# A change to a kernel

A Trainium2 kernel in raw Bass. Each change is traced through the code before it is run; then its result is given, and at the end why.

## The kernel

This version passes the check below. Parts that the changes do not touch are left out, as marked.

~~~python
import concourse.bass as bass
from concourse import mybir
import math
from contextlib import ExitStack
fp32 = mybir.dt.float32
fp16 = mybir.dt.float16
bf16 = mybir.dt.bfloat16
u32 = mybir.dt.uint32
i32 = mybir.dt.int32
ALU = mybir.AluOpType
ACT = mybir.ActivationFunctionType
AX = mybir.AxisListType
P = 128
H, DH = 16, 16
TOP_K = 2
LN_EPS = 1e-5
SIGMOID_ONE = 17.5
class Batch:
    def __init__(self, turn, offset, batches, unroll=2):
        self.turn, self.offset, self.batches, self.unroll = turn, offset, batches, unroll
        self.number = turn * unroll + offset
        self.slot = offset % 2
        self.slot4 = offset % 4
        self.slot8 = offset % 8
    def before(self, n):
        return Batch(self.turn, self.offset - n, self.batches, self.unroll)
    def exists(self):
        return not isinstance(self.number, int) or 0 <= self.number < self.batches
def after(engine, signal, batch, each=1, nth=None):
    if batch.exists():
        nth = each if nth is None else nth
        engine.wait_ge(signal, batch.turn * (batch.unroll * each) + batch.offset * each + nth)
def landed(engine, signals, batch, each=16):
    if batch.exists():
        n = len(signals)
        engine.wait_ge(signals[batch.offset % n],
                       batch.turn * (batch.unroll // n * each) + (batch.offset // n + 1) * each)
def after_up_to(engine, signal, batch, each=1):
    if isinstance(batch.number, int) and batch.number >= batch.batches:
        engine.wait_ge(signal, batch.batches * each)
    else:
# ... lines 42 to 47 stand in the diff
    return Batch(pair.turn, 2 * pair.offset + j, 2 * pair.batches, 2 * pair.unroll)
def after_first(engine, *events):
    for signal, batch in events:
# ... lines 51 to 53 left out
def xattn_moe_kernel(nc, x, ctx_t, wq_t, wq_b, wk_t, wk_b, wv_t, wv_b, wo_t, wo_b,
                     gate_w, gate_b, shared_gu, shared_d, experts_gu, experts_d, out):
    TOKENS, D = x.shape
    BATCHES = TOKENS // P
    E = gate_w.shape[1]
    I = shared_d.shape[0]
# ... lines 60 to 66 stand in the diff
    PART_TILES = tuple(TOP_K * n + E for n in COUNT)
    TILE0 = (0, PART_TILES[0])
    TILES = sum(PART_TILES)
    TC = tuple(-(-n // P) for n in PART_TILES)
    TURN = 8
    TURN0 = (0, PART_TILES[0] // TURN)
    TURNS = (PART_TILES[0] // TURN, PART_TILES[1] // TURN + 1)
    assert all(n % TURN == 0 for n in PART_TILES) and SPLIT % 4 == 0
    assert E & (E - 1) == 0, "an expert's digit has whole bits"
    LAG = 3
# ... lines 77 to 83 stand in the diff
    SLOTS = H // 2
# ... lines 85 to 91 stand in the diff
        for i in range(DRAIN + EARLY // 2):
            step(Batch(0, i, BATCHES, 8))
            if i >= DRAIN:
                for n in range(2 * (i - DRAIN), 2 * (i - DRAIN) + 2):
                    tile_step(Batch(0, n, TILES, TURN))
    def for_experts_and_last(tile_step, last_step):
# ... lines 98 to 111 stand in the diff
        def sb(name, shape, dt=fp32):
            return stack.enter_context(nc.sbuf_tensor(name, shape, dt))
        def pb(name, shape, dt=fp32):
            return stack.enter_context(nc.psum_tensor(name, shape, dt))
        def sem(name):
            return stack.enter_context(nc.semaphore(name))
# ... lines 118 to 131 left out
        attn_bias = sb("attn_bias", [P, D])
# ... lines 133 to 138 left out
        row_iota = sb("row_iota", [P, 1])
        row_mod4 = sb("row_mod4", [P, 1])
        ident = sb("ident", [P, P])
# ... lines 142 to 145 left out
        region_start = sb("region_start", [P, PARTS, E])
        slot_all = sb("slot_all", [P, BATCHES, TOP_K])
        expert_all = sb("expert_all", [P, BATCHES, TOP_K])
        kept = sb("kept", [P, BATCHES, 5])
        gate_all = kept[:, :, 0:TOP_K]
        seen = [sb(f"seen{n}", [P, E], bf16) for n in range(PARTS)]
# ... lines 152 to 158 stand in the diff
        xn_t = two("xn_t", [P, DC, QUAD])
        qk_hi = [sb(f"qk_hi{n}", [P, QUAD], fp16) for n in range(4)]
        qk_lo = [sb(f"qk_lo{n}", [P, QUAD], fp16) for n in range(4)]
        q_room, k_room = two("q_room", [P, SLOTS * QUAD // 2]), two("k_room", [P, SLOTS * QUAD // 2])
        q_t = [room[:].bitcast(fp16).rearrange("p (j t) -> p j t", j=SLOTS) for room in q_room]
        k_t = [room[:].bitcast(fp16).rearrange("p (j t) -> p j t", j=SLOTS) for room in k_room]
        stats1, stats2 = two("stats1", [P, 6]), two("stats2", [P, 6])
# ... lines 166 to 172 left out
        probs = two("probs", [P, 4, HC, P])
        o_un = two("o_un", [P, HC, P])
        o_rec = two("o_rec", [P, HC, 4])
# ... lines 176 to 182 stand in the diff
        top_i = two("top_i", [P, 8], u32)
        chosen = two("chosen", [P, TOP_K, E])
        chosen_bf = two("chosen_bf", [P, E], bf16)
        rank = two("rank", [P, E])
        rank2 = two("rank2", [P, TOP_K, E])
        slot_int = [sb(f"slot_int{n}", [P, TOP_K], u32) for n in range(4)]
# ... lines 189 to 209 stand in the diff
            tiles = [room[:, first + k * width:first + (k + 1) * width] for k in range(n)]
            return tiles if len(shape) == 2 else [a.rearrange("p (c t) -> p c t", c=shape[1]) for a in tiles]
        xe = x_sb
        xe_t = [room[:, :, 2 * P:3 * P] for room in xn_t]
        te, ge = ([room[:, n, 3 * P:3 * P + I] for room in xn_t] for n in range(2))
# ... lines 215 to 225 stand in the diff
        xn3_t = [room[:, :, 0:2 * P] for room in xn_t]
        both = x_res
        ps_s = pb("ps_s", [P, 4, 512])
        b4, b5, b6, b7 = (pb(f"b{n}", [P, 512]) for n in (4, 5, 6, 7))
# ... lines 230 to 242 left out
        pe_y = b4[:, 0:D]
        pe_sh = b5[:, :]
        pe_gsh = b6[:, :]
# ... lines 246 to 252 stand in the diff
        zeroed = sem("zeroed")
        stood = [sem(f"stood{n}") for n in range(2)]
        sent = [sem(f"sent{n}") for n in range(2)]
        x_in = [sem(f"x_in{n}") for n in range(8)]
        halves_out = [sem(f"halves_out{n}") for n in range(4)]
        qk_in = [[sem(f"qk_in{n}_{m}") for m in range(2)] for n in range(4)]
        x1_out = [sem(f"x1_out{n}") for n in range(2)]
        c_in = [sem(f"c_in{n}") for n in range(2)]
        names = """stats1_done mv1_done ve1_done rstd1_done xn_done x_res_done
            xn_turned xnt_kept proj_made hi_done lo_done v_made v_done
            scores_made max_taken max_hi_done max_lo_done max_turned max_kept shifted_made
            probs_done pv_made pv_kept o_turned rec_done o_done
# ... lines 265 to 282 stand in the diff
        def pair_rows(dram, q):
            return dram[bass.ds(q.number * (2 * P), 2 * P), :].rearrange("(j p) d -> p j d", j=2)
        def of_batch(batch, n):
            return kept[:, bass.ds(batch.number, 1), n:n + 1].rearrange("p a b -> p (a b)")
# ... lines 287 to 290 left out
        @block.sync
# ... lines 292 to 298 stand in the diff
                             ).then_inc(c_in[q.slot], 16)
            load_x(Batch(0, 0, BATCHES))
            sp.dma_start(wk_sb[:], chunked(wk_t)).then_inc(wk_in, 16)
# ... lines 302 to 334 left out
            def step(i):
                job, w, n = i.before(3), i.before(LEAD + 2), i.before(-3)
                if n.exists():
                    after(sp, S["x_res_done"], n.before(8))
                    after(sp, S["xn_done"], n.before(8))
                    load_x(n)
                if i.slot4 == 3 and i.before(-1).exists():
                    after(sp, S["v_made"], i.before(4))
                    load_ctx(quad_of(i.before(-1)))
                if 0 <= i.number - 7 < FILLS:
                    sp.wait_ge(consts, 3)
                    fill(0, E * (i.number - 7) // FILLS, E * (i.number - 6) // FILLS)
                if i.number >= 32 and i.number % 4 == 0 and (i.number - 32) // 4 < E:
                    fill(1, (i.number - 32) // 4, (i.number - 32) // 4 + 1)
                    load_expert((i.number - 32) // 4)
                if w.exists():
                    after(sp, S["x1_done"], w)
                    sp.dma_start(rows(x1_dram, w), x1[w.slot][:]).then_inc(x1_out[w.slot], 16)
                if job.exists():
                    keep_halves(job)
                if i.number == DRAIN - 1:
                    sp.wait_ge(S["x_res_done"], BATCHES)
                    sp.wait_ge(S["xn_done"], BATCHES)
                    for n in range(len(xe)):
                        load_tile(Batch(0, n, TILES, TURN))
            first_rows = []
            def load_tile(i):
                part = int(i.number >= PART_TILES[0])
                n = i.number - TILE0[part]
                if n == 0:
                    for k in range(TOP_K):
                        sp.wait_ge(sent[k], 16 * (FIRST[part] + COUNT[part]))
                    sp.wait_ge(S["tables_kept"], 2 * part + 1)
                if n % 4 == 0:
# ... lines 369 to 378 stand in the diff
                    for n in range(2):
# ... lines 380 to 390 stand in the diff
            def last_step(i):
# ... lines 392 to 397 stand in the diff
            for_attention(step, tile_step)
            for_experts_and_last(tile_step, last_step)
            for n in range(2):
                sp.wait_ge(total_out[n], PAIRS // 2 * 16)
        @block.gpsimd
        def _(pool):
            g = nc.gpsimd
            g.iota(col_iota[:], pattern=[[1, P]], base=0, channel_multiplier=0,
                   allow_small_or_imprecise_dtypes=True)
            g.iota(row_int[:], pattern=[[0, 1]], base=0, channel_multiplier=1)
            g.memset(minus_half[:], -0.5).then_inc(consts, 1)
            for n in range(PARTS):
                g.iota(region_start[:, n, :], pattern=[[REGION[n], E]], base=0, channel_multiplier=0,
                       allow_small_or_imprecise_dtypes=True)
# ... lines 412 to 430 left out
            def scatter_free(b, k):
# ... lines 432 to 447 stand in the diff
                n, r, w, k, q = i.before(-1), i.before(5), i.before(LEAD + 2), i.before(LEAD + 4), i.before(LEAD + 5)
                for m in range(2):
                    if q.exists():
                        scatter_free(q, m)
                        stand(q, m)
                        scatter(q, m)
                if r.exists():
                    if isinstance(i.number, int) and r.number == 0:
# ... lines 456 to 462 stand in the diff
                if k.exists():
                    after(pool, S["rank_made"], k)
                    after(pool, S["seen_done"], k.before(1))
                    counts = seen[part_of(k)]
                    g.tensor_tensor(counts[:], counts[:], chosen_bf[k.slot][:],
# ... lines 468 to 508 stand in the diff
            def copy(dst, src):
                return a.activation(dst, src, ACT.Copy)
            act.wait_ge(setup_v, 1)
            def step(i):
# ... lines 513 to 571 left out
            def tile_step(i):
# ... lines 573 to 580 stand in the diff
                    copy(xe_t[i.slot][:], pe_xe[i.slot]).then_inc(S["xe_kept"], 1)
                if t.exists():
                    after(act, S["ge_made"], t)
                    after(act, S["ge_done"], t.before(2))
                    a.activation(te[t.slot][:], pe_gu[t.slot][:, 0:P], ACT.Tanh, scale=0.5
                                 ).then_inc(S["te_done"], 1)
            def last_step(i):
                t = i.before(1)
                if i.number == 0:
                    act.wait_ge(S["gate_done"], 5)
                if i.exists():
                    landed(act, x1_in, i)
                    after(act, S["xn3_turned"], i.before(2))
                    for j in range(2):
                        b = of_pair(i, j)
                        m = a.activation(xn3[i.slot][:, j, :], x1_back[i.slot4][:, j, :], ACT.Identity,
                                         bias=of_batch(b, 2), scale=of_batch(b, 3))
                    m.then_inc(S["xn3_done"], 1)
                    after(act, S["part_done"], i.before(4))
                    for j in range(2):
                        b = of_pair(i, j)
                        m = a.activation(both[b.slot8][:], x1_back[i.slot4][:, j, :], ACT.Identity,
                                         bias=of_batch(b, 2), scale=of_batch(b, 4))
                    m.then_inc(S["both_done"], 1)
                if t.exists():
                    after(act, S["gsh_made"], t)
                    after(act, S["gsh_done"], t.before(2))
                    a.activation(tsh[t.slot][:], pe_gsh[:, 0:2 * P], ACT.Tanh, scale=0.5
                                 ).then_inc(S["tsh_done"], 1)
                if i.exists():
                    after(act, S["xn3_turned"], i)
                    after(act, S["gsh_made"], i.before(2))
                    copy(xn3_t[i.slot], pe_xn3).then_inc(S["xn3_kept"], 1)
# ... lines 614 to 616 left out
        def _(dve):
# ... lines 618 to 637 left out
            def moments(b, stats, mv, ready, done, free):
# ... lines 639 to 641 left out
                v.bn_aggr(mv[b.slot][:, 0:2], stats[b.slot][:]).then_inc(S[done], 1)
            def with_eps(b, mv, ve, ready, done, free):
                after(dve, S[ready], b)
                after(dve, S[free], b.before(2))
# ... lines 646 to 659 stand in the diff
            for c in range(HC):
# ... lines 661 to 663 left out
            def step(i):
                n, job, s, o = i.before(-1), i.before(2), i.before(LEAD), i.before(LEAD + 1)
                w, p, k = i.before(LEAD + 2), i.before(LEAD + 3), i.before(LEAD + 4)
                def maxima(pair):
                    after(dve, S["scores_made"], s, 2, pair // 2 + 1)
                    after(dve, S["max_lo_done"], s.before(2))
                    v.tensor_reduce(neg_max[s.slot][:, pair:pair + 2, :],
                                    ps_s[:, pair:pair + 2, :].rearrange("p r (c t) -> p r c t", c=HC),
                                    axis=AX.X, op=ALU.max, negate=True).then_inc(S["max_taken"], 1)
# ... lines 673 to 679 left out
                if s.exists():
                    after(dve, S["max_hi_done"], s)
                    v.tensor_tensor(max_parts[s.slot][:, :, HC:2 * HC], neg_max[s.slot][:],
                                    max_parts[s.slot][:, :, 0:HC], ALU.subtract).then_inc(S["max_lo_done"], 1)
                if w.exists():
# ... lines 685 to 687 left out
                    landed(dve, x1_out, w.before(2))
# ... lines 689 to 695 stand in the diff
                if n.exists():
# ... lines 697 to 725 left out
                    v.tensor_tensor(rank[k.slot][:], ps_rank, region_start[:, part_of(k), :], ALU.add).then_inc(S["rank_done"], 1)
# ... lines 727 to 762 left out
                if p.exists():
# ... lines 764 to 773 left out
                    v.tensor_tensor(chosen_bf[p.slot][:], chosen[p.slot][:, 0, :], chosen[p.slot][:, 1, :],
                                    ALU.add).then_inc(S["chosen_bf_done"], 1)
                if job.exists():
# ... lines 777 to 779 left out
                    v.scalar_tensor_tensor(qk_lo[kind][:], ps_proj, qk_bias[:, kind:kind + 1], qk_hi[kind][:],
# ... lines 781 to 793 stand in the diff
                else:
                    dve.wait_ge(S["table"], g * TABLE_STEPS + n)
# ... lines 796 to 805 left out
                elif n == 5:
                    v.tensor_scalar_add(final[g][:], tiles_end[g][:], -1.0)
                    v.tensor_scalar(full[g][:], rows_of[g][:], float(P), None, ALU.is_ge)
                    m = v.tensor_scalar_add(last_tile[g][:], tiles_end[g][:, E - 1:E], -1.0)
# ... lines 810 to 815 stand in the diff
                elif n == 9:
# ... lines 817 to 822 left out
                elif n == 12:
# ... lines 824 to 829 stand in the diff
                    m = v.tensor_tensor(sums[g][:, 1, :], tile_iota[g][:], sums[g][:, 1, :], ALU.subtract)
# ... lines 831 to 855 stand in the diff
                    else:
                        m = v.scalar_tensor_tensor(into[:, :, w], before[:, :, w], float(E), digit, ALU.mult, ALU.add)
                m.then_inc(S["packed_done"], 1)
# ... lines 859 to 868 stand in the diff
                    k = DIGITS + 1 - n
                    dve.wait_ge(S["packed_done"], begun + n - 1)
                    put_digit(g, k, packed[g][k % 2], None if k == DIGITS - 1 else packed[g][(k + 1) % 2])
                elif n == DIGITS + 2:
# ... lines 873 to 878 stand in the diff
                    v.scalar_tensor_tensor(kept[:, :, 2], kept[:, :, 2], -1.0, kept[:, :, 3], ALU.mult, ALU.mult)
                    v.tensor_scalar_add(kept[:, :, 4], kept[:, :, 3], 1.0).then_inc(S["norm_ready"], 1)
                if n == 1:
                    dve.wait_ge(S["gate_exp"], BATCHES)
                    dve.wait_ge(S["norm_ready"], 1)
                    v.tensor_scalar_add(gate_all, gate_all, 1.0).then_inc(S["gate_done"], 1)
# ... lines 885 to 889 left out
                    v.tensor_tensor(gate_sum[:], gate_all[:, :, 0], gate_all[:, :, 1], ALU.add).then_inc(S["gate_done"], 1)
# ... lines 891 to 898 left out
            def stage(i):
                if i.number in TILE0:
                    dve.wait_ge(S["tables_kept"], 2 * TILE0.index(i.number) + 2)
                place = i.offset % TURN
# ... lines 903 to 908 left out
                v.tensor_copy(now_gu[i.slot4].rearrange("p c n -> p (c n)"),
                              eg_sb[:, bass.ds(e, 1), :, :].rearrange("p a c n -> p (a c n)"))
# ... lines 911 to 933 stand in the diff
            def last_step(i):
                t, d = i.before(1), i.before(2)
# ... lines 936 to 945 stand in the diff
                    after(dve, S["tsh_done"], t)
                    after(dve, S["hsh_done"], t.before(2))
                    v.scalar_tensor_tensor(gsh[t.slot][:], tsh[t.slot][:], 1.0, pe_gsh[:, 0:2 * P],
                                           ALU.add, ALU.mult).then_inc(S["gsh_done"], 1)
                if d.exists():
# ... lines 951 to 958 stand in the diff
                    after(dve, S["gsh_done"], t)
                    after(dve, S["shared_made"], t.before(2))
                    v.scalar_tensor_tensor(hsh_t[t.slot][:], gsh[t.slot][:], 0.5, pe_gsh[:, 2 * P:4 * P],
                                           ALU.mult, ALU.mult).then_inc(S["hsh_done"], 1)
# ... lines 963 to 972 left out
        def _(pe):
            t = nc.tensor
            t_ = nc.tensor.transpose
            def mm(dst, left, right, first=True, last=True, shared=False):
                return t.matmul(dst, left, right, start=first, stop=last, skip_group_check=shared)
# ... lines 978 to 985 left out
            def step(i):
# ... lines 987 to 1098 left out
                               c == 0, c == DC - 1)
                    m.then_inc(S["v_made"], 1)
# ... lines 1101 to 1112 stand in the diff
                    pe.wait_ge(w_in2, (2 * E + 2) * 16)
                    pe.wait_ge(S["probs_done"], 2 * BATCHES)
                if i.number == EARLY:
                    pe.wait_ge(S["seen_done"], BATCHES)
                    pe.wait_ge(S["rank_done"], BATCHES)
                    pe.wait_ge(S["biased_done"], BATCHES)
# ... lines 1119 to 1124 stand in the diff
                    mm(pe_y, he_t[d.slot][:], now_d[d.number % 6]).then_inc(S["ye_made"], 1)
# ... lines 1126 to 1169 left out
def kernel(**inputs):
# ... lines 1171 to 1175 left out
    rows = lambda n: a[n].reshape(1, -1)
    turned = lambda n: np.ascontiguousarray(a[n].T)
    D = x.shape[-1]
# ... lines 1179 to 1200 left out
~~~

## The check

Each version is built for the chip and then run in the instruction-level simulator with its race detector on. The run must end, and the outputs must be finite and agree with the reference within bounds. A version can fail by a data race, a semaphore race, a deadlock, NaN or inf, wrong values, a read of memory that it has not written, or a refusal by the build. The simulator fills memory that was never written with NaN and refuses most reads of bytes that still belong to an earlier tile.

## Change 1, to the kernel above

~~~diff
--- before.py
+++ after.py
@@ -42,6 +42,8 @@
         after(engine, signal, batch, each)
 def quad_of(batch):
     return Batch(batch.turn, batch.offset // 4, batch.batches // 4, batch.unroll // 4)
+def four_of(tile):
+    return Batch(0, tile.number // 4, tile.batches // 4, 2)
 def pair_of(batch):
     return Batch(batch.turn, batch.offset // 2, batch.batches // 2, batch.unroll // 2)
 def of_pair(pair, j):
@@ -60,7 +62,7 @@
     DC = D // P
     HC = 4
     PARTS = 2
-    SPLIT = 104
+    SPLIT = 96
     FIRST = (0, SPLIT)
     COUNT = (SPLIT, BATCHES - SPLIT)
     REGION = tuple(n * P for n in COUNT)
@@ -77,7 +79,7 @@
     DIGITS = TURN // 2
     DIGIT_BITS = (E - 1).bit_length()
     FILLS = 4
-    TABLE_STEPS = 20
+    TABLE_STEPS = 16
     COLUMN_STEPS = 16
     QUAD = 4 * P
     LEAD = 8
@@ -85,7 +87,9 @@
     PAIRS = BATCHES // 2
     DRAIN = BATCHES + LEAD
     EARLY = 10
-    LAST0 = PART_TILES[0] + LAG + 2
+    LAST0 = PART_TILES[0] + LAG + 3
+    HELD = 2
+    WIDE = D + 2
     def part_of(batch):
         return int(batch.number >= SPLIT)
     def for_attention(step, tile_step):
@@ -98,14 +102,14 @@
         taken = 0
         for n in range(EARLY, TILES + LAG + 1):
             tile_step(Batch(0, n, TILES, TURN))
-            due = max(0, n + 1 - LAST0) * (SPLIT // 2) // (TILES + LAG + 1 - LAST0)
+            due = max(0, n + 1 - LAST0) * (SPLIT // 2 - HELD) // (TILES + LAG + 1 - LAST0)
             for q in range(taken, due):
                 last_step(Batch(0, q, PAIRS, 4))
             taken = due
         for q in range(taken, PAIRS + 4):
             last_step(Batch(0, q, PAIRS, 4))
-    xs_dram = [nc.dram_tensor(f"expert_in{n}", [E * REGION[n], D], fp32).ap() for n in range(PARTS)]
-    ys_dram = [nc.dram_tensor(f"expert_out{n}", [PART_TILES[n] * P, D], fp32).ap() for n in range(PARTS)]
+    xs_dram = [nc.dram_tensor(f"expert_in{n}", [E * REGION[n], WIDE], fp32).ap() for n in range(PARTS)]
+    ys_dram = nc.dram_tensor("expert_out", [TOP_K * TOKENS + (TILES + TOP_K) * P, D], fp32).ap()
     x1_dram = nc.dram_tensor("after_attention", [TOKENS, D], fp32).ap()
     halves_dram = nc.dram_tensor("halves", [2, 4, 3, P, QUAD], fp16).ap()
     with ExitStack() as stack:
@@ -152,7 +156,8 @@
         def two(name, shape, dt=fp32):
             return [sb(f"{name}{n}", shape, dt) for n in range(2)]
         spare_pool, spare_dve = two("spare_pool", [P, 1]), two("spare_dve", [P, 1])
-        x_sb = [sb(f"x_sb{n}", [P, D]) for n in range(8)]
+        x_all = sb("x_all", [P, 8, WIDE])
+        x_sb = [x_all[:, n, :] for n in range(8)]
         x_res = [sb(f"x_res{n}", [P, D]) for n in range(8)]
         xn = two("xn", [P, D])
         c_t = two("c_t", [P, DC, QUAD])
@@ -176,7 +181,7 @@
         o_sb = two("o_sb", [P, D])
         o_t = two("o_t", [P, DC, P])
         x1 = two("x1", [P, D])
-        xn2 = [sb(f"xn2_{n}", [P, D]) for n in range(4)]
+        xn2 = [sb(f"xn2_{n}", [P, WIDE]) for n in range(4)]
         xn2_t = two("xn2_t", [P, DC, P])
         key = two("key", [P, E])
         top_v = two("top_v", [P, 8])
@@ -189,21 +194,20 @@
         rows_of, tiles, tiles_end, final, full, back = (
             two(name, [P, E]) for name in ("rows_of", "tiles", "tiles_end", "final", "full", "back"))
         count_int, tiles_int = two("count_int", [P, E], i32), two("tiles_int", [P, E], i32)
-        edge, jump = two("edge", [P, 2, E + 1]), two("jump", [P, 2, E + 1])
-        out_shift = two("out_shift", [P, E + 1])
-        shift_part = [sb(f"shift_part{n}", [P, COUNT[n] * TOP_K]) for n in range(PARTS)]
-        shifted = [sb(f"shifted{n}", [P, COUNT[n] * TOP_K]) for n in range(PARTS)]
         ones_e = sb("ones_e", [P, E])
         last_tile = two("last_tile", [P, 1])
         tile_iota = [sb(f"tile_iota{n}", [P, TC[n]]) for n in range(PARTS)]
         per_tile = [sb(f"per_tile{n}", [P, 3, TC[n], E]) for n in range(PARTS)]
         sums = [sb(f"sums{n}", [P, 3, TC[n]]) for n in range(PARTS)]
-        table_col = [sb(f"table_col{n}", [P, 2, TC[n]]) for n in range(PARTS)]
+        table_col = [sb(f"table_col{n}", [P, 3, TC[n]]) for n in range(PARTS)]
         turn_tab = sb("turn_tab", [1, 2 * sum(TURNS)], i32)
         packed = [[sb(f"packed{g}_{n}", [1, TURNS[g], 2]) for n in range(2)] for g in range(PARTS)]
-        expert_row = sb("expert_row", [1, TURN * (sum(TURNS) + 2)])
+        expert_row = sb("expert_row", [P, TURN * (sum(TURNS) + 2)])
         row_tab = [sb(f"row_tab{n}", [1, TC[n] * P], i32) for n in range(PARTS)]
-        zeros = sb("zeros", [P, D])
+        zeros = sb("zeros", [P, WIDE])
+        dest = two("dest", [P, 4], u32)
+        place = two("place", [P, 4])
+        aside = sb("aside", [P, TILES])
         gate_sum = sb("gate_sum", [P, BATCHES])
         def carved(room, first, n, shape=(P, D)):
             width = math.prod(shape[1:])
@@ -215,11 +219,10 @@
         he_t = carved(k_room[0], 0, 2, (P, I))
         now_gu = carved(probs[0][:].rearrange("p r c t -> p (r c t)"), 0, 4, (P, DC, 2 * I))
         now_d = carved(v_room, 10 * D, 6)
-        ye = carved(k_room[0], 2 * I, 4)
+        ye = carved(probs[1][:].rearrange("p r c t -> p (r c t)"), 0, 8)
         tsh, gsh, hsh_t = (carved(v_room, 4 * n * I, 2, (P, 2 * I)) for n in range(3))
-        out_row = sb("out_row", [P, BATCHES * TOP_K], u32)
         pair = (P, 2, D)
-        first, second = carved(q_room[0], 0, 8), carved(q_room[1], 0, 8)
+        y_back = [two_rows for room in q_room for two_rows in carved(room, 0, 2, (P, 2, TOP_K * D))]
         xn3, part = carved(k_room[1], 0, 2, pair), carved(k_room[1], 4 * D, 2, pair)
         total = carved(v_room, 12 * I, 2, pair)
         x1_back = [half for room in c_t for half in carved(room[:].rearrange("p c t -> p (c t)"), 0, 2, pair)]
@@ -246,7 +249,8 @@
         pe_xn3 = b7[:, :].rearrange("p (c t) -> p c t", c=DC)
         ps_count = b7[:, 2 * E:3 * E]
         ps_rows = [b4[0:1, 0:TC[0] * P], b7[0:1, 0:TC[1] * P]]
-        ps_experts = [b4[0:1, 2 * P:2 * P + TC[0] * P], b7[0:1, 2 * P:2 * P + TC[1] * P]]
+        ps_experts = [b4[:, 2 * P:2 * P + TC[0] * P], b7[:, 2 * P:2 * P + TC[1] * P]]
+        ps_repeated = [b4[:, 0:TC[0] * P], b7[:, 3 * P:3 * P + TC[1] * P]]
         wk_in, wq_in, wv_in, w_in, w_in2 = (sem(n) for n in ("wk_in", "wq_in", "wv_in", "w_in", "w_in2"))
         consts, setup_v, setup_p, setup_pe, setup_done = (
             sem(n) for n in ("consts", "setup_v", "setup_p", "setup_pe", "setup_done"))
@@ -265,18 +269,18 @@
             ot_made ot_kept wo_made x1_done stats2_done mv2_done ve2_done rstd2_done xn2_done
             x2_turned x2_kept logits_made biased_done key_done topv_done topi_done expert_done
             chosen_done chosen_bf_done gate_exp norm_kept rank_made seen_done
-            rank_done rank2_done slotf_done slot_done
-            norm_ready counted packed_done table tables_turned tables_kept shift_done gate_done
-            xe_turned xe_kept staged ge_made te_done ge_done he_done ye_made ye_done
+            rank_done rank2_done slotf_done slot_done labelled
+            norm_ready counted packed_done table tables_turned tables_kept gate_done
+            xe_turned xe_kept staged ge_made te_done ge_done he_done ye_made ye_done which_done place_done dest_done aside_done
             centred_done xn3_done both_done xn3_turned xn3_kept gsh_made tsh_done gsh_done hsh_done
             shared_made part_done part2_done
             total_done""".split()
         S = {n: sem(n) for n in names}
         xe_in = [sem(f"xe_in{n}") for n in range(8)]
-        ye_out = [sem(f"ye_out{n}") for n in range(4)]
+        ye_out = [sem(f"ye_out{n}") for n in range(8)]
         total_out = [sem(f"total_out{n}") for n in range(2)]
         x1_in = [sem(f"x1_in{n}") for n in range(4)]
-        first_in, second_in = ([sem(f"{name}{n}") for n in range(8)] for name in ("first_in", "second_in"))
+        y_in = [sem(f"y_in{n}") for n in range(4)]
         block = stack.enter_context(nc.Block())
         def rows(dram, batch):
             return dram[bass.ds(batch.number * P, P), :]
@@ -292,7 +296,7 @@
         def _(sp):
             chunked = lambda w: w.rearrange("(c p) n -> p c n", p=P)
             def load_x(n):
-                sp.dma_start(x_sb[n.slot8][:], rows(x, n)).then_inc(x_in[n.slot8], 16)
+                sp.dma_start(x_sb[n.slot8][:, 0:D], rows(x, n)).then_inc(x_in[n.slot8], 16)
             def load_ctx(q):
                 tokens = bass.ds(q.number * QUAD, QUAD)
                 sp.dma_start(c_t[q.slot][:], ctx_t[:, tokens].rearrange("(c p) t -> p c t", p=P)
@@ -369,10 +373,11 @@
                     first_rows[:] = read_registers(mybir.EngineType.SP, row_tab[part][0:1, n:n + 4],
                                                    E * REGION[part] - P)
                 after(sp, S["xe_turned"], i.before(8))
+                after(sp, S["place_done"], four_of(i.before(8)))
                 sp.dma_start(xe[i.slot8][:], xs_dram[part][bass.ds(first_rows[n % 4], P), :]
                              ).then_inc(xe_in[i.slot8], 16)
             def tile_step(i):
-                ahead, y = i.before(-8), i.before(LAG + 1)
+                ahead = i.before(-8)
                 if ahead.exists():
                     load_tile(ahead)
                 if i.number == LAST0 - 8:
@@ -380,11 +385,15 @@
                         sp.wait_ge(x1_out[n], BATCHES // 2 * 16)
                     for n in range(2):
                         load_x1(Batch(0, n, PAIRS, 4))
-                if y.exists():
-                    part = int(y.number >= PART_TILES[0])
-                    row = (y.number - TILE0[part]) * P
-                    after(sp, S["ye_done"], y)
-                    sp.dma_start(ys_dram[part][row:row + P, :], ye[y.slot4][:]).then_inc(ye_out[y.slot4], 16)
+            def load_y(q):
+                if 2 * q.number in FIRST:
+                    part = FIRST.index(2 * q.number)
+                    for n in range(8):
+                        sp.wait_ge(ye_out[n], (TILE0[part] + PART_TILES[part]) // 8 * 16)
+                after(sp, S["part2_done"], q.before(4))
+                sp.dma_start(y_back[q.slot4],
+                             ys_dram[bass.ds(q.number * (4 * P), 4 * P), :].rearrange("(j p k) d -> p j (k d)", j=2, k=TOP_K)
+                             ).then_inc(y_in[q.slot4], 16)
             def load_x1(q):
                 after(sp, S["both_done"], q.before(4))
                 sp.dma_start(x1_back[q.slot4], pair_rows(x1_dram, q)).then_inc(x1_in[q.slot4], 16)
@@ -392,6 +401,8 @@
                 ahead, o = i.before(-2), i.before(3)
                 if ahead.exists():
                     load_x1(ahead)
+                if i.exists():
+                    load_y(i)
                 if o.exists():
                     after(sp, S["total_done"], o)
                     sp.dma_start(pair_rows(out, o), total[o.slot]).then_inc(total_out[o.slot], 16)
@@ -432,16 +443,31 @@
                 if k == 0 and b.number in FIRST:
                     pool.wait_ge(zeroed, 16 * E * (part_of(b) + 1))
                 after(pool, S["slot_done"], b)
+                after(pool, S["labelled"], b)
                 after(pool, sent[k], b.before(1), 16)
             def scatter(b, k):
                 g.indirect_dma_start(
                     xs_dram[part_of(b)][:, :], bass.IndirectOffsetOnAxis(ap=slot_int[b.slot4][:, k:k + 1], axis=0),
                     xn2[b.slot4][:], None).then_inc(sent[k], 16)
+            def label(b):
+                after(pool, S["xn2_done"], b)
+                g.iota(xn2[b.slot4][:, D:D + 1], pattern=[[0, 1]], base=TOP_K * P * b.number, channel_multiplier=TOP_K,
+                       allow_small_or_imprecise_dtypes=True)
+                after(pool, S["expert_done"], b)
+                g.tensor_copy(xn2[b.slot4][:, D + 1:D + 2],
+                              expert_all[:, bass.ds(b.number, 1), 0:1].rearrange("p a b -> p (a b)")
+                              ).then_inc(S["labelled"], 1)
             norm_pow(Batch(0, 0, BATCHES), ve1, mv1, S["ve1_done"], S["xn_done"], S["rstd1_done"])
             for n in range(PARTS):
                 g.iota(tile_iota[n][:], pattern=[[P, TC[n]]], base=0, channel_multiplier=1,
                        allow_small_or_imprecise_dtypes=True)
-            g.memset(zeros[:], 0.0)
+            g.memset(zeros[:, 0:D], 0.0)
+            g.iota(zeros[:, D:D + 1], pattern=[[0, 1]], base=TOP_K * TOKENS + TILES * P, channel_multiplier=TOP_K,
+                   allow_small_or_imprecise_dtypes=True)
+            for n in range(PARTS):
+                g.iota(aside[:, TILE0[n]:TILE0[n] + PART_TILES[n]], pattern=[[P, PART_TILES[n]]],
+                       base=TOP_K * TOKENS + TILE0[n] * P, channel_multiplier=1, allow_small_or_imprecise_dtypes=True)
+            g.memset(zeros[:, D + 1:D + 2], 0.0)
             g.memset(expert_row[:], 0.0)
             g.memset(ones_e[:], 1.0).then_inc(consts, 1)
             def step(i):
@@ -456,7 +482,7 @@
                         pool.wait_ge(setup_done, 1)
                     landed(pool, x_in, r)
                     after(pool, S["x1_done"], r.before(8))
-                    g.tensor_tensor(x_res[r.slot8][:], x_sb[r.slot8][:], attn_bias[:],
+                    g.tensor_tensor(x_res[r.slot8][:], x_sb[r.slot8][:, 0:D], attn_bias[:],
                                     ALU.add).then_inc(S["x_res_done"], 1)
                 if n.exists():
                     norm_pow(n, ve1, mv1, S["ve1_done"], S["xn_done"], S["rstd1_done"])
@@ -468,41 +494,21 @@
                                     ALU.add).then_inc(S["seen_done"], 1)
                 if w.exists():
                     norm_pow(w, ve2, mv2, S["ve2_done"], S["norm_kept"], S["rstd2_done"])
-            def place_rows(part):
-                pool.wait_ge(S["table"], TABLE_STEPS * (part + 1))
-                pool.wait_ge(S["slot_done"], FIRST[part] + COUNT[part])
-                begun = part * (4 * E + 2)
-                own = slice(FIRST[part], FIRST[part] + COUNT[part])
-                slots = slot_all[:, own, :].rearrange("p b k -> p (b k)")
-                g.tensor_copy(shifted[part][:], slots).then_inc(S["shift_done"], 1)
-                for n in range(2 * E):
-                    at = (slice(None), n % 2, slice(n // 2, n // 2 + 1))
-                    pool.wait_ge(S["shift_done"], begun + 2 * n + 1)
-                    g.tensor_scalar(shift_part[part][:], slots, edge[part][at], jump[part][at], ALU.is_ge, ALU.mult
-                                    ).then_inc(S["shift_done"], 1)
-                    pool.wait_ge(S["shift_done"], begun + 2 * n + 2)
-                    g.tensor_tensor(shifted[part][:], shifted[part][:], shift_part[part][:], ALU.add
-                                    ).then_inc(S["shift_done"], 1)
-                pool.wait_ge(S["shift_done"], begun + 4 * E + 1)
-                g.tensor_copy(out_row[:, FIRST[part] * TOP_K:(FIRST[part] + COUNT[part]) * TOP_K], shifted[part][:]
-                              ).then_inc(S["shift_done"], 1)
-            def gather(i):
-                part = part_of(i)
-                if i.number in FIRST:
-                    pool.wait_ge(S["shift_done"], (part + 1) * (4 * E + 2))
-                    for n in range(4):
-                        pool.wait_ge(ye_out[n], (TILE0[part] + PART_TILES[part]) // 4 * 16)
-                after(pool, S["part2_done"], pair_of(i.before(8)))
-                for k, (dst, signal) in enumerate(((first, first_in), (second, second_in))):
-                    column = i.number * TOP_K + k
-                    g.indirect_dma_start(dst[i.slot8], None, ys_dram[part][:, :], bass.IndirectOffsetOnAxis(
-                        ap=out_row[:, column:column + 1], axis=0)).then_inc(signal[i.slot8], 16)
-            for i in range(BATCHES + LEAD + 5):
-                step(Batch(0, i, BATCHES, 8))
-            for part in range(PARTS):
-                place_rows(part)
-            for n in range(BATCHES):
-                gather(Batch(0, n, BATCHES, 8))
+                if k.exists():
+                    label(k)
+            def tile_step(i):
+                d = i.before(LAG)
+                if d.exists():
+                    after(pool, S["dest_done"], four_of(d))
+                    after(pool, S["ye_done"], d)
+                    g.indirect_dma_start(
+                        ys_dram[:, :], bass.IndirectOffsetOnAxis(
+                            ap=dest[four_of(d).slot][:, d.slot4:d.slot4 + 1], axis=0),
+                        ye[d.slot8], None).then_inc(ye_out[d.slot8], 16)
+            def last_step(i):
+                pass
+            for_attention(step, tile_step)
+            for_experts_and_last(tile_step, last_step)
         @block.scalar
         def _(act):
             a = nc.scalar
@@ -573,8 +579,8 @@
                 t, d = i.before(1), i.before(LAG)
                 if d.exists():
                     after(act, S["ye_made"], d)
-                    landed(act, ye_out, d.before(4))
-                    copy(ye[d.slot4][:], pe_y).then_inc(S["ye_done"], 1)
+                    landed(act, ye_out, d.before(8))
+                    copy(ye[d.slot8], pe_y).then_inc(S["ye_done"], 1)
                 if i.exists():
                     after(act, S["xe_turned"], i)
                     after(act, S["ge_made"], i.before(2))
@@ -646,14 +652,14 @@
                 v.tensor_scalar_add(ve[b.slot][:], mv[b.slot][:, 1:2], LN_EPS).then_inc(S[done], 1)
             def normalise(b, source, target, mv, ready, done):
                 after(dve, ready, b)
-                v.tensor_scalar(target[b.offset % len(target)][:], source[b.offset % len(source)][:], mv[b.slot][:, 0:1],
+                v.tensor_scalar(target[b.offset % len(target)][:, 0:D], source[b.offset % len(source)][:, 0:D], mv[b.slot][:, 0:1],
                                 mv[b.slot][:, 2:3], ALU.subtract, ALU.mult).then_inc(done, 1)
             def normalise_x(b):
                 after(dve, S["xn_turned"], b.before(2))
                 normalise(b, x_sb, xn, mv1, S["rstd1_done"], S["xn_done"])
             first_batch = Batch(0, 0, BATCHES)
             landed(dve, x_in, first_batch)
-            v.bn_stats(stats1[0][:], x_sb[0][:]).then_inc(S["stats1_done"], 1)
+            v.bn_stats(stats1[0][:], x_sb[0][:, 0:D]).then_inc(S["stats1_done"], 1)
             moments(first_batch, stats1, mv1, "stats1_done", "mv1_done", "xn_done")
             with_eps(first_batch, mv1, ve1, "mv1_done", "ve1_done", "rstd1_done")
             dve.wait_ge(setup_v, 2)
@@ -689,7 +695,7 @@
                     v.tensor_tensor(x1[w.slot][:], ps_wo, x_res[w.slot8][:], ALU.add).then_inc(S["x1_done"], 1)
                 if n.exists():
                     landed(dve, x_in, n)
-                    v.bn_stats(stats1[n.slot][:], x_sb[n.slot8][:]).then_inc(S["stats1_done"], 1)
+                    v.bn_stats(stats1[n.slot][:], x_sb[n.slot8][:, 0:D]).then_inc(S["stats1_done"], 1)
                 if w.exists():
                     after(dve, S["x1_done"], w)
                     v.bn_stats(stats2[w.slot][:], x1[w.slot][:]).then_inc(S["stats2_done"], 1)
@@ -781,13 +787,12 @@
                                            ALU.add, ALU.subtract).then_inc(S["lo_done"], 1)
                 if k.exists() and 0 <= 2 * (k.number - SPLIT - 1) < TABLE_STEPS:
                     table_step(0, 2 * (k.number - SPLIT - 1) + 1)
-                if 0 <= 3 * (i.number - BATCHES - 4) <= DIGITS + 2:
+                if 0 <= 3 * (i.number - BATCHES - 4) <= DIGITS + 3:
                     for n in range(3):
                         turn_step(0, 3 * (i.number - BATCHES - 4) + n)
             def table_step(g, n):
                 along = lambda t: t.unsqueeze(2).to_broadcast([P, TC[g], E])
                 across = lambda t: t.unsqueeze(1).to_broadcast([P, TC[g], E])
-                starts = region_start[:, g, :]
                 if n == 0:
                     dve.wait_ge(S["counted"], g + 1)
                     dve.wait_ge(consts, 3)
@@ -810,6 +815,8 @@
                 elif n == 6:
                     m = v.scalar_tensor_tensor(back[g][:], tiles[g][:], float(P), rows_of[g][:], ALU.mult, ALU.subtract)
                 elif n == 7:
+                    v.tensor_scalar(table_col[g][:, 2, :], tile_iota[g][:], last_tile[g][:, 0:1], float(P),
+                                    ALU.is_gt, ALU.mult)
                     m = v.tensor_tensor(back[g][:], back[g][:], full[g][:], ALU.mult)
                 elif n == 8:
                     m = v.tensor_scalar(tile_iota[g][:], tile_iota[g][:], last_tile[g][:, 0:1], None, ALU.min)
@@ -824,6 +831,7 @@
                     m = v.tensor_reduce(sums[g][:], per_tile[g][:], axis=AX.X, op=ALU.add)
                 elif n == 13:
                     v.tensor_copy(table_col[g][:, 0, :], sums[g][:, 0, :])
+                    v.tensor_tensor(table_col[g][:, 2, :], table_col[g][:, 2, :], sums[g][:, 2, :], ALU.max)
                     m = v.scalar_tensor_tensor(sums[g][:, 2, :], sums[g][:, 0, :], float(REGION[g]), sums[g][:, 2, :],
                                                ALU.mult, ALU.subtract)
                 elif n == 14:
@@ -831,25 +839,11 @@
                 elif n == 15:
                     m = v.scalar_tensor_tensor(table_col[g][:, 1, :], sums[g][:, 1, :], float(P), sums[g][:, 2, :],
                                                ALU.mult, ALU.add)
-                elif n == 16:
-                    m = v.tensor_tensor(out_shift[g][:, 0:E], tiles_end[g][:], tiles[g][:], ALU.subtract)
-                elif n == 17:
-                    m = v.scalar_tensor_tensor(out_shift[g][:, 0:E], out_shift[g][:, 0:E], float(P), starts,
-                                               ALU.mult, ALU.subtract)
-                elif n == 18:
-                    v.tensor_copy(edge[g][:, 0, 0:E], starts)
-                    v.tensor_copy(jump[g][:, 0, 0:1], out_shift[g][:, 0:1])
-                    v.tensor_copy(jump[g][:, 1, 0:E], back[g][:])
-                    v.tensor_scalar_add(edge[g][:, 1, 0:E], tiles[g][:], -1.0)
-                    m = v.tensor_tensor(jump[g][:, 0, 1:E], out_shift[g][:, 1:E], out_shift[g][:, 0:E - 1], ALU.subtract)
-                elif n == 19:
-                    v.tensor_tensor(jump[g][:, 0, 1:E], jump[g][:, 0, 1:E], back[g][:, 0:E - 1], ALU.subtract)
-                    m = v.scalar_tensor_tensor(edge[g][:, 1, 0:E], edge[g][:, 1, 0:E], float(P), starts, ALU.mult, ALU.add)
                 m.then_inc(S["table"], 1)
             def put_digit(g, n, into, before):
                 for w in range(2):
                     first_digit = TURN0[g] * TURN + w * DIGITS + n
-                    digit = expert_row[:, first_digit:first_digit + TURN * TURNS[g]].rearrange(
+                    digit = expert_row[0:1, first_digit:first_digit + TURN * TURNS[g]].rearrange(
                         "p (t f) -> p t f", f=TURN)[:, :, 0]
                     if before is None:
                         m = v.tensor_copy(into[:, :, w], digit)
@@ -859,10 +853,10 @@
             def turn_step(g, n):
                 begun = g * (DIGITS + 1)
                 if n == 0:
-                    dve.wait_ge(S["tables_turned"], 2 * g + 1)
+                    dve.wait_ge(S["tables_turned"], 3 * g + 1)
                     v.tensor_copy(row_tab[g][:], ps_rows[g]).then_inc(S["tables_kept"], 1)
                 elif n == 1:
-                    dve.wait_ge(S["tables_turned"], 2 * g + 2)
+                    dve.wait_ge(S["tables_turned"], 3 * g + 2)
                     v.tensor_copy(expert_row[:, TILE0[g]:TILE0[g] + PART_TILES[g]], ps_experts[g][:, 0:PART_TILES[g]]
                                   ).then_inc(S["packed_done"], 1)
                 elif n <= DIGITS + 1:
@@ -873,6 +867,11 @@
                     dve.wait_ge(S["packed_done"], begun + DIGITS + 1)
                     v.tensor_copy(turn_tab[:, 2 * TURN0[g]:2 * (TURN0[g] + TURNS[g])],
                                   packed[g][0][:].rearrange("p t w -> p (t w)")).then_inc(S["tables_kept"], 1)
+                elif n == DIGITS + 3:
+                    dve.wait_ge(S["tables_turned"], 3 * g + 3)
+                    own = aside[:, TILE0[g]:TILE0[g] + PART_TILES[g]]
+                    v.scalar_tensor_tensor(own, ps_repeated[g][:, 0:PART_TILES[g]], row_iota[:, 0:1], own,
+                                           ALU.is_gt, ALU.mult).then_inc(S["aside_done"], 1)
             def finish_kept(n):
                 if n == 0:
                     dve.wait_ge(S["norm_kept"], BATCHES)
@@ -911,23 +910,51 @@
                 after(dve, S["ye_made"], i.before(6))
                 v.tensor_copy(now_d[i.number % 6], ed_sb[:, bass.ds(e, 1), :].rearrange("p a n -> p (a n)")
                               ).then_inc(S["staged"], 1)
+            def of_four(i, n):
+                first = i.slot8
+                return x_all[:, first:first + 4, D + n:D + n + 1].rearrange("p b a -> p (b a)")
+            def which(i):
+                for n in range(4):
+                    landed(dve, xe_in, i.before(-n))
+                after(dve, S["dest_done"], four_of(i.before(8)))
+                v.tensor_tensor(place[four_of(i).slot][:], of_four(i, 1), expert_row[:, i.number:i.number + 4],
+                                ALU.not_equal).then_inc(S["which_done"], 1)
+            def place_rows(i):
+                after(dve, S["which_done"], four_of(i))
+                v.tensor_tensor(place[four_of(i).slot][:], place[four_of(i).slot][:], of_four(i, 0), ALU.add
+                                ).then_inc(S["place_done"], 1)
+            def set_rows(i):
+                if i.number in TILE0:
+                    dve.wait_ge(S["aside_done"], TILE0.index(i.number) + 1)
+                after(dve, S["place_done"], four_of(i))
+                for n in range(5, 9):
+                    landed(dve, ye_out, i.before(n))
+                v.tensor_tensor(dest[four_of(i).slot][:], place[four_of(i).slot][:], aside[:, i.number:i.number + 4],
+                                ALU.max).then_inc(S["dest_done"], 1)
             def tile_step(i):
                 t = i.before(1)
                 if i.number == 0:
                     stage(i)
+                if i.slot4 == 0 and i.exists():
+                    which(i)
                 if i.before(-1).exists():
                     stage(i.before(-1))
+                if i.slot4 == 0 and i.exists():
+                    place_rows(i)
                 if t.exists():
                     after(dve, S["te_done"], t)
                     v.scalar_tensor_tensor(ge[t.slot][:], te[t.slot][:], 1.0, pe_gu[t.slot][:, 0:I],
                                            ALU.add, ALU.mult).then_inc(S["ge_done"], 1)
+                if i.slot4 == 0 and i.exists():
+                    set_rows(i)
+                if t.exists():
                     after(dve, S["ge_done"], t)
                     after(dve, S["ye_made"], t.before(2))
                     v.scalar_tensor_tensor(he_t[t.slot][:], ge[t.slot][:], 0.5, pe_gu[t.slot][:, I:2 * I],
                                            ALU.mult, ALU.mult).then_inc(S["he_done"], 1)
                 if 0 <= i.number - EARLY - 2 < TABLE_STEPS:
                     table_step(1, i.number - EARLY - 2)
-                if 0 <= i.number - EARLY - TABLE_STEPS - 4 <= DIGITS + 2:
+                if 0 <= i.number - EARLY - TABLE_STEPS - 4 <= DIGITS + 3:
                     turn_step(1, i.number - EARLY - TABLE_STEPS - 4)
                 if 0 <= i.number - EARLY - TABLE_STEPS - DIGITS - 8 < 6:
                     finish_kept(i.number - EARLY - TABLE_STEPS - DIGITS - 8)
@@ -936,10 +963,10 @@
                 if d.exists():
                     after(dve, S["both_done"], d)
                     after(dve, S["total_done"], d.before(2))
+                    landed(dve, y_in, d)
                     for j in range(2):
                         b = of_pair(d, j)
-                        landed(dve, first_in, b)
-                        m = v.scalar_tensor_tensor(part[d.slot][:, j, :], first[b.slot8], of_batch(b, 0), both[b.slot8][:],
+                        m = v.scalar_tensor_tensor(part[d.slot][:, j, :], y_back[d.slot4][:, j, 0:D], of_batch(b, 0), both[b.slot8][:],
                                                    ALU.mult, ALU.add)
                     m.then_inc(S["part_done"], 1)
                 if t.exists():
@@ -951,8 +978,7 @@
                     after(dve, S["part_done"], d)
                     for j in range(2):
                         b = of_pair(d, j)
-                        landed(dve, second_in, b)
-                        m = v.scalar_tensor_tensor(part[d.slot][:, j, :], second[b.slot8], of_batch(b, 1),
+                        m = v.scalar_tensor_tensor(part[d.slot][:, j, :], y_back[d.slot4][:, j, D:2 * D], of_batch(b, 1),
                                                    part[d.slot][:, j, :], ALU.mult, ALU.add)
                     m.then_inc(S["part2_done"], 1)
                 if t.exists():
@@ -1101,12 +1127,22 @@
                 if i.number == BATCHES + 3:
                     pe.wait_ge(S["lo_done"], BATCHES)
                     turn_tables(0)
+                if i.number == BATCHES + 5:
+                    spread_repeated(0)
             def turn_tables(g):
                 pe.wait_ge(S["table"], g * TABLE_STEPS + COLUMN_STEPS)
-                for n, table in ((1, ps_rows[g]), (0, ps_experts[g])):
-                    for c in range(TC[g]):
-                        m = mm(table[:, c * P:(c + 1) * P], table_col[g][:, n, c:c + 1], ident[:])
-                    m.then_inc(S["tables_turned"], 1)
+                for c in range(TC[g]):
+                    m = mm(ps_rows[g][:, c * P:(c + 1) * P], table_col[g][:, 1, c:c + 1], ident[:])
+                m.then_inc(S["tables_turned"], 1)
+                spread_table(g, 0, ps_experts[g])
+            def spread_table(g, n, table):
+                for c in range(TC[g]):
+                    m = mm(table[:, c * P:(c + 1) * P], table_col[g][:, n, c:c + 1].to_broadcast([P, P]), ident[:])
+                m.then_inc(S["tables_turned"], 1)
+            def spread_repeated(g):
+                pe.wait_ge(S["tables_kept"], 2 * g + 1)
+                pe.wait_ge(S["packed_done"], g * (DIGITS + 1) + 1)
+                spread_table(g, 2, ps_repeated[g])
             def tile_step(i):
                 t, d = i.before(1), i.before(LAG)
                 if i.number == 0:
@@ -1119,6 +1155,8 @@
                     mm(ps_count, ones_bf[:], seen[1][:]).then_inc(S["counted"], 1)
                 if i.number == EARLY + TABLE_STEPS + 2:
                     turn_tables(1)
+                if i.number == EARLY + TABLE_STEPS + 6:
+                    spread_repeated(1)
                 if d.exists():
                     after(pe, S["he_done"], d)
                     after(pe, S["ye_done"], d.before(1))
~~~

### Trace

1. Hunks in the diff's order.
 - Adds `four_of`; `SPLIT` 104→96; `TABLE_STEPS` 20→16; `LAST0`, `HELD` and `WIDE = D + 2`; `due` changes.
 - `xs_dram` rows become `WIDE`; `ys_dram` becomes one tensor.
 - `x_sb` becomes views of `x_all`; `xn2` and `zeros` widen; `dest`, `place` and `aside` are added; `edge`, `jump`, `shifted` and `out_row` go.
 - `ye` moves to `probs[1]` with 8 slots; `y_back` takes over `q_room`; `ps_experts` covers all partitions; `ps_repeated` is new.
 - Semaphores: `labelled`, `which_done`, `place_done`, `dest_done`, `aside_done`, eight `ye_out`, four `y_in`.
 - SP: `load_tile` gains a wait, `load_y` replaces the plain store. Pool: `label` and a scatter of `ye`, replacing row placement and gathers.
 - ACT: `ye` slot8. DVE: the repeated-row table, `which`, `place_rows`, `set_rows`, reads of `y_back`. PE: `spread_table`, `spread_repeated`.

2. Sizes. Unprinted shapes are taken as D=256, I=128, E=16, BATCHES=128, which fit the carving and bank widths. `PART_TILES` = (208, 80), TILES=288, `TC` = (2, 1). Both are multiples of 8. `q_room` holds 8·512/2 = 2048 words; two `y_back` of 2·512 fill it. `probs[1]` has 4·4·128 = 2048 words; 8·256 fills it. `ps_repeated[1]` is b7 columns 384:512, inside the bank. SBUF shrinks overall: `shift_part`, `shifted` and `out_row` outweigh `aside`'s 1152 bytes. Semaphores fall in number.

3. Labels. `label(b)` writes 2·(128b+p) and the first expert. Can it overwrite a row that scatter b−4 still reads? Label k=i−12 follows `scatter_free(q)` with q=i−13, which waited both `sent[k]` through batch i−14; b−4 is i−16. Closed. `scatter_free` waits `labelled`, and a completed copy implies each Q7 core's earlier iota, since the Trainium skill's "TensorE: Matmul & The Clock Gate" page states that GPSIMD is strict FIFO per core.

4. Fill. `zeros` has 0:D, D and D+1 all written before `consts` reaches 3, which SP awaits. Filler address tops out at 32768+36864+254+1 = 69887; `ys_dram` has 32768+290·128 = 69888 rows. In bounds. The body of `fill` is left out, so its width cannot be checked here.

5. Table steps. Part 0 runs k=97..104, two steps each, 0..15; PE awaits 16 at step 131. Step 7 reads `tile_iota` before step 8 clamps it, giving 128 for surplus tiles. Step 13 takes the max with `sums[:, 2]` before the next instruction overwrites that sum. A final tile pulled back by r rows therefore has repeated=r; a surplus tile has 128.

6. Spreading. The matmul of a broadcast column with `ident` gives table[n] on every partition. `spread_repeated(0)` at PE step 133 overwrites `ps_rows[0]`; it waits `tables_kept`≥1 and `packed_done`≥1, so both DVE reads of b4 are over. DVE reads it at step 134 (n=7) after `tables_turned`≥3. The first `pe_y` write needs `he_done` of tile 0, later in DVE's order. For part 1: turn at tile 28, DVE n=0,1 at 30,31, spread at 32 with waits 3 and 6, read at 37, `finish_kept` from 38. Counts match: 3 turned, 2 kept, 5 packed per part. DVE reads `ps_rows`, in the same bank as `ps_experts`, only after later PE work that it has waited for: `scores_made` from PE step 132 in part 0, and `te_done` of tile 29, behind `ge_made`, in part 1. The old pair of groups shared the bank in quadrant 0; the new writes extend that only to partitions DVE does not read then.

7. Row choice. `which` gives 1 where the tile's expert is not the first choice; adding the label gives 2·token+k, matching `"(j p k) d -> p j (k d)"`. `aside` is (repeated > p)·own, and max sends repeated rows to unique rows from 32768 up. Do two tiles then write one token row? A repeated row goes aside in the second tile, so no. Filler rows might share a dump row across tiles, but only where an expert has fewer than 128 rows in a part; the means are 1536 and 512.

8. `x_all` reuse. Load of tile 8 waits `xe_turned` 1 and `place_done` 1; tile 12 waits `place_done` 2. `of_four(8)` covers slots 0..3 and waits tiles 8..11 with `xe_in` ≥32. Tile 284 waits 285..287, all existing. Closed against overwrite.

9. `dest` reuse. `set_rows(8)` overwrites slot 0 and waits `ye_out` of tiles 0..3. Can this deadlock? Tile 3's scatter is pool tile_step 6, needing `dest_done` 1 and `ye_done` 4; ACT and PE reach those at their step 6, fed by `he_done` 4 from DVE step 4. None needs DVE step 8. At 284 the wait covers 276..279, issued by pool step 282. No cycle. One scatter per `ye_out` semaphore is in flight, so thresholds are unambiguous.

10. Pool's loop. The attention loop has 128+8+5 = 141 steps, equal to the old BATCHES+LEAD+5. Pool tile 3 falls in step 137 and waits `ye_done` 1, reachable from PE and ACT in their own step 137. The last routing scatters at 138..140 are not needed by tiles 0..3. No hang is seen.

11. `ye` in `probs[1]`: ACT writes tile 0 only after `ye_made`, which follows every earlier PE read in completion order. The eighth-back scatter is awaited.

12. `load_y`. Pair 0 runs after tile 215, as (215−213)·46//78 = 1, and waits 208/8·16 = 416 on every `ye_out`. Pair 48 waits 576; the loop ends at pair 45, so this falls after all tiles. Slot reuse waits `part2_done` of q−4, produced by DVE last_step(q−2). `y_in` threshold is (q//4+1)·16. Both halves are read before `part2_done`.

13. Does a part 0 load overlap part 1 scatters in the single `ys_dram`? By actual indices part 1 writes token rows from 2·12288 = 24576 up, or aside rows; pairs 0..47 read below 24576. Disjoint. A detector that took an indirect write as the whole tensor would object, which the printed code does not settle. `of_four` merges a trailing size-1 dimension of step 1 with step 258; expressible as four elements at step 258.

14. Weighing. No certain fault appears. Possible faults are the coarse view of the shared `ys_dram` and the omitted `fill` width. The riskiest new access is `dest` rewritten under in-flight scatters, closed by `landed(dve, ye_out, i.before(n))` for n of 5..8. The forecast is a pass.

Verdict before the run: it passes the check (chance of passing: 70 in 100).

### Result

The version passed the check.

## Why change 1 passed

A near version read memory that it had not written, or went out of bounds:

~~~text
RuntimeError: Attempt to read data for sbuf tensor dest0 (id: 162) accessed memory that's uninitialized
~~~

From that version to this one:

~~~diff
--- before.py
+++ after.py
@@ -946,6 +946,7 @@
                     v.scalar_tensor_tensor(ge[t.slot][:], te[t.slot][:], 1.0, pe_gu[t.slot][:, 0:I],
                                            ALU.add, ALU.mult).then_inc(S["ge_done"], 1)
-                    if i.slot4 == 0 and i.exists():
-                        set_rows(i)
+                if i.slot4 == 0 and i.exists():
+                    set_rows(i)
+                if t.exists():
                     after(dve, S["ge_done"], t)
                     after(dve, S["ye_made"], t.before(2))
~~~

The easiest place to break is the first use of `dest`. Pool's `tile_step` scatters tile 0 with `ap=dest[four_of(d).slot][:, d.slot4:d.slot4 + 1]` after waiting for `dest_done` ≥ 1. That slot is written by `set_rows(0)` in DVE step 0, where `t = i.before(1)` is tile −1 and does not exist. Here `if i.slot4 == 0 and i.exists():` stands outside `if t.exists():`, so the call runs: it waits for `aside_done` and `place_done`, writes `dest[0]` and raises `dest_done` to 1.

In the near version the call sat inside `if t.exists():`. Step 0 skipped it, and `set_rows(4)` wrote `dest[1]` and supplied the first increment. Pool's threshold of 1 was then met while `dest[0]` had no writer. Its next writer, `set_rows(8)`, waits on `ye_out` of tiles 0..3, so it comes after their scatters. That is the message's `dest0` ... `uninitialized`.

The rule comes from the code and the message: a counting wait shows how many writes happened, not which slot was written. Reuse is held by `landed(dve, ye_out, i.before(n))` for n = 5..8.

The trace in hindsight. The forecast rested mainly on steps 8 to 10. Step 9 correctly tests `dest` reuse from `set_rows(8)` and uses "`dest_done` 1", but never asks which call supplies that first increment when tile −1 does not exist. The first-trip guard therefore went untested. Step 2 assumed sizes, and steps 4 and 5 lean on left-out lines. The pass settles, for the checker, the filler doubt and step 13's coarse view of `ys_dram`.

To carry over. When a write to a slotted buffer is placed among blocks of a lagged pipeline, run step 0 by hand and check that its guard tests the item written, not the lagging item; a later slot's increment can satisfy the first reader's count.
